# A change to a kernel

A Trainium2 kernel in raw Bass. Each change is traced through the code before it is run; then its result is given, and at the end why.

## The inputs

From the reference program:

~~~python
kernel_name = 'mk_perceiver_d1_seqx_r4_7af2ab'
~~~

The reference program's inputs, by name, type and shape:

~~~text
x: float32 [2, 256, 512]
ctx_1024: float32 [2, 4096, 256]
mask_BxS2_bf1: bool [2, 4096]
L0_xattn_Wq: float32 [512, 2048]
L0_xattn_Wk: float32 [256, 1024]
L0_xattn_Wv: float32 [256, 1024]
L0_xattn_Wo: float32 [2048, 512]
L0_attn_q_w: float32 [512, 512]
L0_attn_q_b: float32 [512]
L0_attn_k_w: float32 [512, 512]
L0_attn_k_b: float32 [512]
L0_attn_v_w: float32 [512, 512]
L0_attn_v_b: float32 [512]
L0_attn_o_w: float32 [512, 512]
L0_attn_o_b: float32 [512]
L0_ffn_gate_w: float32 [512, 8]
L0_ffn_w1: float32 [8, 512, 2048]
L0_ffn_b1: float32 [8, 2048]
L0_ffn_w2: float32 [8, 2048, 512]
L0_ffn_b2: float32 [8, 512]
L0_ffn_wd: float32 [8, 512, 32]
L0_ffn_wu: float32 [8, 32, 512]
L0_ffn_sw1: float32 [512, 2048]
L0_ffn_sb1: float32 [2048]
L0_ffn_sw2: float32 [2048, 512]
L0_ffn_sb2: float32 [512]
L0_ffn_swd: float32 [512, 32]
L0_ffn_swu: float32 [32, 512]
~~~

## The kernel

This version passes the check below. Parts that the changes do not touch are left out, as marked.

~~~python
import concourse.bass as bass
from concourse import mybir
from contextlib import ExitStack
F32 = mybir.dt.float32
F32R = mybir.dt.float32r
BF16 = mybir.dt.bfloat16
U8 = mybir.dt.uint8
U32 = mybir.dt.uint32
ACT = mybir.ActivationFunctionType
ALU = mybir.AluOpType
AX = mybir.AxisListType
P = 128
BANK = 512
B, TQ, D = 2, 256, 512
TT = B * TQ // P
RT = TQ // P
KC = D // P
# ... lines 18 to 28 left out
    def sb(self, name, shape, dt=F32):
        return self.ctx.enter_context(self.nc.sbuf_tensor(f"{self.tag}_{name}", shape, dt))
# ... lines 31 to 34 left out
class Chain:
    def __init__(self, eng, sem):
        self.eng, self.sem, self.n = eng, sem, 0
    def link(self, ins):
        self.n += 1
        ins.then_inc(self.sem, 1)
        self.eng.wait_ge(self.sem, self.n)
# ... lines 42 to 71 left out
    at = i * KC // RT * D + c % (KC // RT) * D
# ... lines 73 to 78 left out
def queries(nc, x, wq, ctx_in, q_dram, X, ident, prob):
# ... lines 80 to 82 left out
    with ExitStack() as ctx:
        t = Tensors(nc, ctx, "qry")
        ln = ln_scratch(t)
        xn = t.sb("xn", [P, TT, D])
        xh, xl = t.sb("xh", [P, KC, B * TQ], F32R), t.sb("xl", [P, KC, B * TQ], F32R)
# ... lines 88 to 91 left out
        x_ld, ident_ok, var_ready, root_ready, xn_ready = (t.sem(n) for n in ("x_ld", "ident_ok", "var_ready", "root_ready", "xn_ready"))
        xT_ps, xT_hi, xT_lo, w_hi, w_lo, q_ps, q_done, chain, ctx_ld = (
            t.sem(n) for n in ("xT_ps", "xT_hi", "xT_lo", "w_hi", "w_lo", "q_ps", "q_done", "chain", "ctx_ld"))
# ... lines 95 to 116 left out
        def _(v):
            ch = Chain(v, chain)
# ... lines 119 to 181 left out
def cross(nc, ctx_in, mask, wk, wv, wo, q_dram, v_dram, attn_w, X, ident, prob):
# ... lines 183 to 208 left out
        at = b * PER_BATCH + FIRST + (QT if b else 0)
# ... lines 210 to 218 left out
    with ExitStack() as ctx:
# ... lines 220 to 375 left out
        def _(pool):
# ... lines 377 to 379 left out
            def output_low(u):
                pool.wait_ge(s["w_hi"], wo_count(u))
                nc.gpsimd.tensor_tensor(wol[:, :, :], wo_sb[:, :, :], woh[:, :, :].bitcast(F32), ALU.subtract).then_inc(s["w_lo"], 1)
            def keys_low(u):
                pool.wait_ge(s["w_hi"], wk_count(u))
                nc.gpsimd.tensor_tensor(wl[:, :, :], wf[:, :, :], wh[:, :, :].bitcast(F32), ALU.subtract).then_inc(s["w_lo"], 1)
            def mask_bias(b):
                pool.wait_ge(s["mask_ld"], (b + 1) * 32)
                for n in range(MASKS):
                    k = S // MASKS
                    nc.gpsimd.tensor_scalar(maskb[:, n * k:(n + 1) * k], mask_u8[n // 2][:, n % 2 * k:(n % 2 + 1) * k],
                                            1.0, -NEG, ALU.subtract, ALU.mult).then_inc(s["mask_ok"], 1)
# ... lines 392 to 429 left out
        def _(act):
# ... lines 431 to 436 left out
            def pt_high(u, k):
# ... lines 438 to 440 left out
                act.activation(pth[:, k % PT, :], tp[k % PT][:, :], ACT.Copy).then_inc(s["pt_hi"], 1)
            def values_high(u, n):
# ... lines 443 to 445 left out
                act.activation(vh[:, n % VR, :, :], vraw[:, :, :], ACT.Copy).then_inc(s["v_hi"], 1)
            def keys_high(R, n, op):
                act.wait_ge(s["ring_full"], R + (k_at(n, op) + 1))
                act.activation(kh[:, n % KR, :], ring[k_at(n, op) % RING][:, :], ACT.Copy).then_inc(s["keys_hi"], 1)
            def keys_weight_high(u):
                act.wait_ge(s["wk_ld"], u * 16 + 16)
                act.activation(wh[:, :, :], wf[:, :, :], ACT.Copy).then_inc(s["w_hi"], 1)
            def query_high(u, R):
                act.wait_ge(s["q_ld"], u * 16 + 16)
                act.wait_ge(s["ring_full"], R)
                act.activation(qh[:, :, :], qf[:, :, :], ACT.Copy).then_inc(s["q_hi"], 1)
            def output_weight_high(u, done):
                act.wait_ge(s["wo_ld"], u * 16 + 16)
                act.wait_ge(s["ring_full"], done)
                act.activation(woh[:, :, :], wo_sb[:, :, :], ACT.Copy).then_inc(s["w_hi"], 1)
            def output_high(u):
                act.wait_ge(s["pv_done"], u * SCH + SCH)
                act.activation(oh, ov[:, :], ACT.Copy).then_inc(s["o_hi"], 1)
            def context_high(b, n, c):
                at = first_op(b) + ctx_at(n, c)
                act.wait_ge(s["ring_full"], first_base(b) + at + 1)
                act.activation(ctxh[:, c, n * BANK:(n + 1) * BANK], ring[at % RING][:, :], ACT.Copy).then_inc(s["keys_hi"], 1)
            def values_weight_high(b, quad):
# ... lines 469 to 471 left out
                act.activation(kh[:, quad * CC:(quad + 1) * CC, :], wv_raw(quad), ACT.Copy).then_inc(s["q_hi"], 1)
# ... lines 473 to 551 left out
        def _(v):
            def pt_low(u, k):
                v.wait_ge(s["pt_hi"], u * SCH + (k + 1))
                v.tensor_tensor(ptl[:, k % PT, :], tp[k % PT][:, :], pth[:, k % PT, :].bitcast(F32), ALU.subtract).then_inc(s["pt_lo"], 1)
            def keys_low(b, R, u, n, op):
                v.wait_ge(s["keys_hi"], k_count(b, u, n))
                v.tensor_tensor(kl[:, n % KR, :], ring[k_at(n, op) % RING][:, :], kh[:, n % KR, :].bitcast(F32), ALU.subtract).then_inc(s["ring_free"], 1)
            def scores_out(R, n, t, op):
                at = s_at(n, t, op)
                v.wait_ge(s["ring_full"], R + (at + 1))
                v.sem_inc(s["scores_seen"], 1)
                v.tensor_tensor_reduce(probs(t, n * BANK, (n + 1) * BANK), ring[at % RING][:, :], maskb[:, n * BANK:(n + 1) * BANK],
                                       op0=ALU.add, op1=ALU.max, scale=1.0, scalar=NEG, accum_out=mx[:, t, n:n + 1]).then_inc(s["ring_free"], 1)
            def maxima(R, op):
                v.wait_ge(s["ring_free"], R + (s_at(SB - 1, QT - 1, op) + 1))
                v.tensor_reduce(nmax[:, :], mx[:, :, :], op=ALU.max, axis=AX.X, negate=True).then_inc(s["max_ready"], 1)
            def inverse(u):
                v.wait_ge(s["p_ready"], u * (QT * SB) + QT * SB)
                v.tensor_reduce(rinv[:, :], rs[:, :, :], op=ALU.add, axis=AX.X).then_inc(s["inv_chain"], 1)
# ... lines 571 to 573 left out
                v.tensor_scalar(rinv[:, :], rinv[:, :], anyv[:, 0:1], None, ALU.mult).then_inc(s["inv_chain"], 1)
            def residual(b, R, at, t, u):
                if t == 0:
                    v.wait_ge(s["inv_chain"], u * 3 + 3)
                if t >= RT:
                    v.wait_ge(s["ring_free"], R + (at - RT + 1))
                v.wait_ge(s["ring_full"], R + (at + 1))
                w = X[:, b * RT + t % RT, :]
                v.scalar_tensor_tensor(w, ring[at % RING][:, :], rinv[:, t:t + 1], w, ALU.mult, ALU.add).then_inc(s["ring_free"], 1)
            def output_low(u):
                v.wait_ge(s["o_hi"], u + 1)
                v.tensor_tensor(ol, ov[:, :], oh.bitcast(F32), ALU.subtract).then_inc(s["o_lo"], 1)
            def query_low(b, u):
                v.wait_ge(s["q_hi"], q_count(b, u))
                v.tensor_tensor(ql[:, :, :], qf[:, :, :], qh[:, :, :].bitcast(F32), ALU.subtract).then_inc(s["q_lo"], 1)
            def context_low(b, n, c):
                at = first_op(b) + ctx_at(n, c)
                v.wait_ge(s["keys_hi"], ctx_count(b, n, c))
                v.tensor_tensor(ctxl[:, c, n * BANK:(n + 1) * BANK], ring[at % RING][:, :],
                                ctxh[:, c, n * BANK:(n + 1) * BANK].bitcast(F32), ALU.subtract).then_inc(s["ring_free"], 1)
            def values_weight_low(b, quad):
                v.wait_ge(s["q_hi"], wv_count(b, quad))
                v.tensor_tensor(kl[:, quad * CC:(quad + 1) * CC, :], wv_raw(quad), kh[:, quad * CC:(quad + 1) * CC, :].bitcast(F32),
                                ALU.subtract).then_inc(s["q_lo"], 1)
# ... lines 598 to 603 left out
            def any_valid(b):
                v.wait_ge(s["mask_ok"], (b + 1) * MASKS)
                for n in range(SB):
                    v.tensor_reduce(anyp[:, n:n + 1], maskb[:, n * BANK:(n + 1) * BANK], op=ALU.max, axis=AX.X).then_inc(s["any_chain"], 1)
                v.wait_ge(s["any_chain"], b * (SB + 2) + SB)
                v.tensor_reduce(anyv[:, :], anyp[:, :], op=ALU.max, axis=AX.X).then_inc(s["any_chain"], 1)
# ... lines 610 to 612 left out
            def first_part(b):
                u = b * HKV - 1
                R = first_base(b)
# ... lines 616 to 688 left out
        def _(pe):
# ... lines 690 to 726 left out
            def score(R, n, t, op):
# ... lines 728 to 731 left out
                rows = slice(t % RT * P, (t % RT + 1) * P)
# ... lines 733 to 819 left out
def selfattn(nc, a, X, ident, prob):
# ... lines 821 to 825 left out
    with ExitStack() as ctx:
        t = Tensors(nc, ctx, "att")
        ln = ln_scratch(t)
        xn = t.sb("xn", [P, TT, D])
        xh, xl = t.sb("xh", [P, KC, B * TQ], F32R), t.sb("xl", [P, KC, B * TQ], F32R)
# ... lines 831 to 847 left out
        bank = [t.ps(f"bank{i}") for i in range(8)]
        s_ps = (bank[0:1], bank[1:3])
        t_ps = (bank[3:4], bank[4:6])
# ... lines 851 to 861 left out
        def _(sp):
# ... lines 863 to 865 left out
            for i, n in enumerate(("v", "o")):
                sp.dma_start(vo_bias[:, i, :], a[f"L0_attn_{n}_b"].rearrange("(o d) -> o d", o=1).to_broadcast([P, D])).then_inc(s["vo_ld"], 16)
        @block.gpsimd
        def _(pool):
# ... lines 870 to 876 left out
            pool.wait_ge(s["xn_ready"], 1)
            nc.gpsimd.tensor_tensor(X[:, :, :], X[:, :, :], vo_bias[:, 1:2, :].to_broadcast([P, TT, D]), ALU.add).then_inc(s["xb_ok"], 1)
            def keys(n, it):
                nc.gpsimd.tensor_copy(ks[it][:, :], kT[:, bass.ds(n, 1), it * P:(it + 1) * P].rearrange("p o j -> p (o j)")).then_inc(s["ks_ok"], 1)
            def values(n, it, first):
                if not first:
                    pool.wait_ge(s["o_ps"], n * RT + (it - 1))
                    pool.sem_inc(s["pool_seen"], 1)
                nc.gpsimd.tensor_copy(vs[it][:, :, :], V[:, bass.ds(n, 1), 0:it + 1, :].rearrange("p o r j -> p (o r) j")).then_inc(s["vs_ok"], 1)
            def normalise(n, it):
                for hs, done in parts(n, it)[:1]:
                    pool.wait_ge(s["inv_ok"], done)
                    pool.sem_inc(s["pool_seen"], 1)
                    w = sc[it][:, hs, :]
                    nc.gpsimd.tensor_tensor(w, w, rsum[it][:, hs].unsqueeze(2).to_broadcast([P, HC // (it + 1), (it + 1) * P]), ALU.mult).then_inc(s["norm_ok"], 1)
# ... lines 892 to 910 left out
        def _(v):
            ch = Chain(v, s["chain"])
            def weight(i):
                w, c = i // KC, i % KC
                if w < 3:
                    v.wait_ge(s["wT_hi"], i + 1)
                    v.tensor_tensor(wTl[w][:, c, :], bank[i % 4][:, :], wTh[w][:, c, :].bitcast(F32), ALU.subtract).then_inc(s["wT_ok"], 1)
# ... lines 918 to 921 left out
            v.engine_nop().then_inc(s["xn_ready"], 1)
# ... lines 923 to 926 left out
            for c in range(KC):
                v.wait_ge(s["xT_hi"], c + 1)
                v.tensor_tensor(xl[:, c, :], bank[4 + c][:, :], xh[:, c, :].bitcast(F32), ALU.subtract).then_inc(s["xT_lo"], 1)
            v.wait_ge(s["bias_ok"], 1)
            v.wait_ge(s["consts"], 3)
# ... lines 932 to 940 left out
            def scores(n, it):
                J = (it + 1) * P
                for j, (hs, done) in enumerate(parts(n, it)):
                    v.wait_ge(s["s_ps"], done)
                    v.sem_inc(s["s_seen"], 1)
# ... lines 946 to 951 left out
                    v.tensor_scalar(nmax[it][:, hs], mx[it][:, hs], -1.0, None, ALU.mult).then_inc(s["max_ok"], 1)
            def inverse(n, it):
# ... lines 954 to 956 left out
                if it == 1:
                    v.wait_ge(s["inv_ok"], done)
                    w = sc[it][:, hs, :]
                    v.tensor_tensor(w, w, rsum[it][:, hs].unsqueeze(2).to_broadcast([P, HC // 2, 2 * P]), ALU.mult).then_inc(s["norm2_ok"], 1)
# ... lines 961 to 982 left out
            for i in range(TT):
                v.wait_ge(s["v_ps"], i + 1)
                v.tensor_tensor(V.rearrange("p (b c) r n -> p b r c n", b=B)[:, i // RT, i % RT], bank[4 + i][:, :].rearrange("p (c n) -> p c n", c=KC),
                                vo_bias[:, 0, :].rearrange("p (c n) -> p c n", c=KC), ALU.add).then_inc(s["v_ok"], 1)
# ... lines 987 to 992 left out
            for i in range(TT):
                v.wait_ge(s["out_ps"], i + 1)
                v.tensor_tensor(X[:, i, :], X[:, i, :], bank[i][:, :], ALU.add).then_inc(s["out_ok"], 1)
        @block.scalar
        def _(act):
            act.activation(ln["table"][:, :], ident[:, 0:1], ACT.Sqrt)
            act.wait_ge(s["var_ready"], 1)
            act.activation(ln["root"][:, :], ln["veps"][:, :], ACT.Sqrt).then_inc(s["root_ready"], 1)
            def weight(i):
                act.wait_ge(s["wT_ps"], i + 1)
                act.activation(wTh[i // KC][:, i % KC, :], bank[i % 4][:, :], ACT.Copy).then_inc(s["wT_hi"], 1)
            for i in range(2 * KC):
                weight(i)
            for c in range(KC):
                act.wait_ge(s["xT_ps"], c + 1)
                act.activation(xh[:, c, :], bank[4 + c][:, :], ACT.Copy).then_inc(s["xT_hi"], 1)
# ... lines 1009 to 1022 left out
            def turned(n, it):
                for j in range(it + 1):
                    act.wait_ge(s["t_ps"], n * BANKS + (it + j + 1))
                    act.activation(cT[it][:, j, :], t_ps[it][j][:, :], ACT.Copy).then_inc(s["cT_ok"], 1)
# ... lines 1027 to 1037 left out
        def _(pe):
# ... lines 1039 to 1050 left out
            pe.matmul(bank[4][:, 0:2 * KC], bias_rows[:, :], ident[0:2 * KC, 0:2 * KC], start=True, stop=True).then_inc(s["bias_ps"], 1)
            pe.wait_ge(s["xn_ready"], 1)
            pe.wait_ge(s["bias_ok"], 1)
            for c in range(KC):
                for i in range(TT):
                    m = pe.transpose(bank[4 + c][:, i * P:(i + 1) * P], xn[:, i, c * P:(c + 1) * P], ident[:, :])
                m.then_inc(s["xT_ps"], 1)
            pe.wait_ge(s["xT_lo"], KC)
# ... lines 1059 to 1075 left out
            def transposes(n, it, first):
# ... lines 1077 to 1079 left out
                for j in range(it + 1):
# ... lines 1081 to 1084 left out
                    m.then_inc(s["t_ps"], 1)
# ... lines 1086 to 1106 left out
            for i in range(TT):
                pe.wait_ge(s["k_ok"], i + 1)
                for n, (y, wt, c) in enumerate((y, wt, c) for y, wt in ((xl, wTh), (xh, wTl), (xh, wTh)) for c in range(KC)):
# ... lines 1110 to 1114 left out
            with pe.Fori(2, N - 1) as n:
                steps(n, False, False, False)
            steps(N - 1, False, False, True)
            values(N - 1, 1, False)
            for i in range(TT):
                pe.wait_ge(s["o_ok"], (i // RT + 1) * (U // B))
# ... lines 1121 to 1127 stand in the diff
    F = 4 * D
    FC = F // P
    R = 32
    STRIDE = 1024
    SB1 = E * KC
    PG = 4
# ... lines 1134 to 1139 stand in the diff
        w2_1 = t.sb("w2_1", [P, FC, D])
# ... lines 1141 to 1147 stand in the diff
        lg = t.sb("lg", [P, TT, E])
        small = t.sb("small", [P, TT])
        top, topp = t.sb("top", [P, TT, 8]), t.sb("topp", [P, TT, 8])
        topi, topf = t.sb("topi", [P, TT, 8], U32), t.sb("topf", [P, TT, 8])
        onehot = t.sb("onehot", [P, TT, K, E])
        cnt = t.sb("cnt", [P, TT, K, E])
        ids = t.sb("ids", [P, TT, K])
        tri, all1 = t.sb("tri", [P, P]), t.sb("all1", [P, P])
# ... lines 1156 to 1170 stand in the diff
        with ExitStack() as first:
            f = Tensors(nc, first, "sh")
            xn = f.sb("xn", [P, TT, D])
            xnT = f.sb("xnT", [P, KC, B * TQ])
            xTh, xTl = f.sb("xTh", [P, KC, B * TQ], F32R), f.sb("xTl", [P, KC, B * TQ], F32R)
            s1h, s1l = ([f.sb(f"{n}{i}", [P, KC, P], F32R) for i in range(2)] for n in ("s1h", "s1l"))
            s2h, s2l = ([f.sb(f"{n}{i}", [P, D], F32R) for i in range(2)] for n in ("s2h", "s2l"))
# ... lines 1178 to 1181 left out
        lgT = rows[0:E, 0, :]
        rS = bufT[0:R, 0, :, :].rearrange("p c n -> p (c n)")[:, 0:B * TQ]
        second = ctx.enter_context(ExitStack())
        f = Tensors(nc, second, "ex")
# ... lines 1186 to 1193 stand in the diff
            sp.dma_start(gate[:, :, :], a["L0_ffn_gate_w"].rearrange("(c p) e -> p c e", p=P)).then_inc(s["gate_ld"], 16)
            for g in range(FC // PG):
                w = slice(g * PG * P, (g + 1) * PG * P)
                sp.dma_start(w1[1][:, :, w], a["L0_ffn_sw1"][:, w].rearrange("(c p) n -> p c n", p=P)).then_inc(sw_ld[min(g, 2)], 16)
# ... lines 1198 to 1201 left out
            def expert_loads(e, i):
                for c in range(KC):
                    sp.dma_start(w1[i][:, c, :], a["L0_ffn_w1"][bass.ds(e, 1), c * P:(c + 1) * P, :].rearrange("o p n -> (o p) n")).then_inc(w1_ld[i], 16)
                sp.dma_start(wd[i][:, :, :], a["L0_ffn_wd"][bass.ds(e, 1), :, :].rearrange("o (c p) r -> p (o c) r", p=P)).then_inc(ad_ld[i], 16)
                sp.dma_start(wu[i][:, :], a["L0_ffn_wu"][bass.ds(e, 1), :, :].rearrange("o r n -> (o r) n")).then_inc(ad_ld[i], 16)
            def expert_loads2(e, i):
# ... lines 1208 to 1217 stand in the diff
            expert_loads(1, 1)
            expert_loads2(1, 1)
            with sp.Fori(0, (E - 2) // 2) as m:
                for q in range(2):
                    e = m * 2 + q
# ... lines 1223 to 1248 stand in the diff
            ln_vector(v, ch, X, xn, ln, s["root_ready"], s["var_ready"])
            v.engine_nop().then_inc(s["xn_ready"], 1)
            for c in range(KC):
                v.wait_ge(s["xT_ok"], c + 1)
                v.tensor_tensor(xTl[:, c, :], bank[c][:, :], xTh[:, c, :].bitcast(F32), ALU.subtract).then_inc(s["xT_lo"], 1)
            v.wait_ge(s["bT_ps"], 2)
            v.tensor_copy(b1_cols[:, :], bank[7][:, 0:P]).then_inc(s["bT_ok"], 1)
            v.tensor_copy(b_cols[:, :], bank[7][:, P:P + SB1 + FC]).then_inc(s["bT_ok"], 1)
            def first_low(n, q):
                v.wait_ge(s["s1_hi"], n + 1)
                v.tensor_tensor(s1l[q][:, :, :], w1[1][:, :, bass.ds(n * P, P)], s1h[q][:, :, :].bitcast(F32), ALU.subtract).then_inc(s["s1_lo"], 1)
            def second_low(n, q):
                v.wait_ge(s["s2_hi"], n + 1)
                v.tensor_tensor(s2l[q][:, :], w2[1][:, bass.ds(n, 1), :].rearrange("p o n -> p (o n)"), s2h[q][:, :].bitcast(F32), ALU.subtract).then_inc(s["s2_lo"], 1)
            def shared(n, q, left):
                v.wait_ge(s["sh_hi"], n + 1)
                v.tensor_tensor(hl[q][:, :], hf[q][:, :], hh[q][:, :].bitcast(F32), ALU.subtract).then_inc(s["sh_lo"], 1)
                if left > 2:
                    first_low(n + 2, q)
                if left > 1:
                    second_low(n + 1, 1 - q)
            first_low(0, 0)
            v.wait_ge(s["lgT_ps"], 1)
# ... lines 1272 to 1278 stand in the diff
            ch.link(v.tensor_tensor(lg[:, :, :], lg[:, :, :], small[:, :].unsqueeze(2).to_broadcast([P, TT, E]), ALU.subtract))
            ch.link(v.tensor_scalar(lg[:, :, :], lg[:, :, :], LOWEST, None, ALU.max))
            for i in range(TT):
                v.max(top[:, i, :], lg[:, i, :]).then_inc(s["chain"], 1)
            ch.n += TT
            v.wait_ge(s["chain"], ch.n)
# ... lines 1285 to 1287 left out
            ch.link(v.tensor_copy(topf[:, :, :], topi[:, :, :]))
            for i in range(TT):
                for k in range(K):
                    v.tensor_scalar(onehot[:, i, k, :], iota8[:, :], topf[:, i, k:k + 1], None, ALU.is_equal).then_inc(s["oh_ok"], 1)
# ... lines 1292 to 1294 left out
            ch.link(v.tensor_reduce(small[:, :], prob[:, :, :], op=ALU.add, axis=AX.X))
            ch.link(v.reciprocal(small[:, :], small[:, :]))
            ch.link(v.tensor_tensor(topp[:, :, :], topp[:, :, :], small[:, :].unsqueeze(2).to_broadcast([P, TT, 8]), ALU.mult))
            v.wait_ge(s["cnt_ps"], 1)
            ch.link(v.tensor_tensor(cnt[:, :, :, :].rearrange("p i k e -> p (i k e)"), bank[7][:, 0:TT * K * E],
                                    onehot[:, :, :, :].rearrange("p i k e -> p (i k e)"), ALU.mult))
            v.wait_ge(s["oh_ok"], TT * K)
# ... lines 1302 to 1331 stand in the diff
            v.wait_ge(s["rows_ok"], K)
            def turned(e):
# ... lines 1334 to 1368 stand in the diff
            r = s["rows_ld"]
            act.dma_start(b1_rows[:, :], a["L0_ffn_b1"].rearrange("e (c p) -> (e c) p", p=P)).then_inc(r, 16)
            act.dma_start(b_rows[0:SB1, :], a["L0_ffn_b2"].rearrange("e (c p) -> (e c) p", p=P)).then_inc(r, 16)
            act.dma_start(b_rows[SB1:SB1 + FC, :], a["L0_ffn_sb1"].rearrange("(c p) -> c p", p=P)).then_inc(r, 16)
            act.dma_start(sb2[:, :], a["L0_ffn_sb2"].rearrange("(o d) -> o d", o=1).to_broadcast([P, D])).then_inc(r, 16)
            act.wait_ge(s["var_ready"], 1)
            act.activation(ln["root"][:, :], ln["veps"][:, :], ACT.Sqrt).then_inc(s["root_ready"], 1)
            for c in range(KC):
                act.wait_ge(s["xT_ps"], c + 1)
                act.activation(xTh[:, c, :], bank[c][:, :], ACT.Copy)
                act.activation(xnT[:, c, :], bank[c][:, :], ACT.Copy).then_inc(s["xT_ok"], 1)
            def first_high(n, q, early):
                if not early:
                    act.wait_ge(s["sh_ps"], n - 1)
                act.activation(s1h[q][:, :, :], w1[1][:, :, bass.ds(n * P, P)], ACT.Copy).then_inc(s["s1_hi"], 1)
            def second_high(n, q, early):
                if not early:
                    act.wait_ge(s["s2_ps"], n - 1)
                act.activation(s2h[q][:, :], w2[1][:, bass.ds(n, 1), :].rearrange("p o n -> p (o n)"), ACT.Copy).then_inc(s["s2_hi"], 1)
            def shared(n, q, early, left):
# ... lines 1389 to 1391 left out
                act.activation(hf[q][:, :], h_ps[q][:, :], ACT.Gelu, bias=b_cols[:, bass.ds(SB1 + n, 1)]).then_inc(s["sh_ok"], 1)
# ... lines 1393 to 1395 left out
                act.activation(hh[q][:, :], hf[q][:, :], ACT.Copy).then_inc(s["sh_hi"], 1)
                if left > 2:
                    first_high(n + 2, q, False)
                if left > 1:
                    second_high(n + 1, 1 - q, n == 0 if early else False)
# ... lines 1401 to 1407 left out
            act.activation(topp[:, :, :], top[:, :, :], ACT.Exp).then_inc(s["exp_ok"], 1)
            act.wait_ge(s["bT_ok"], 2)
            for n in range(6):
                if n == 2:
                    act.wait_ge(sw_ld[1], 32)
                shared(n, n % 2, n < 2, FC - n)
# ... lines 1414 to 1459 stand in the diff
            for c in range(KC):
                for i in range(TT):
                    m = pe.transpose(bank[c][:, i * P:(i + 1) * P], xn[:, i, c * P:(c + 1) * P], ident[:, :])
                m.then_inc(s["xT_ps"], 1)
            pe.wait_ge(s["rows_ld"], 64)
            pe.transpose(bank[7][:, 0:P], b1_rows[:, :], ident[:, :]).then_inc(s["bT_ps"], 1)
            pe.transpose(bank[7][:, P:P + SB1 + FC], b_rows[:, :], ident[0:SB1 + FC, 0:SB1 + FC]).then_inc(s["bT_ps"], 1)
            pe.wait_ge(s["xT_ok"], KC)
            pe.wait_ge(s["gate_ld"], 16)
            for c in range(KC):
                m = pe.matmul(bank[6][0:E, :], gate[:, c, :], xnT[:, c, :], start=c == 0, stop=c == KC - 1)
            m.then_inc(s["lgT_ps"], 1)
            def shared_hidden(n, q, early=False):
                pe.wait_ge(s["s1_lo"], n + 1)
                if not early:
                    pe.wait_ge(s["sh_ok"], n - 1)
                for i, (w, y, c) in enumerate((w, y, c) for w, y in ((s1l, xTh), (s1h, xTl), (s1h, xTh)) for c in range(KC)):
                    m = pe.matmul(h_ps[q][:, :], w[q][:, c, :], y[:, c, :], start=i == 0, stop=i == 3 * KC - 1)
# ... lines 1478 to 1485 left out
            def id_rows(k):
                for i in range(TT):
                    m = pe.matmul(bank[7][:, i * P:(i + 1) * P], ids[:, i, k:k + 1].to_broadcast([P, P]), ident[:, :], start=True, stop=True)
                m.then_inc(s["rows_ps"], 1)
            pe.wait_ge(s["xT_lo"], KC)
            shared_hidden(0, 0, True)
            pe.wait_ge(s["bT_ok"], 2)
            pe.wait_ge(s["lgT_ok"], 1)
            for i in range(TT):
                m = pe.transpose(bank[7][:, LG_AT + i * E:LG_AT + (i + 1) * E], rows[0:E, 0, i * P:(i + 1) * P], ident[0:E, 0:E])
            m.then_inc(s["lg_ps"], 1)
            shared_hidden(1, 1, True)
            pe.wait_ge(s["sad_ld"], 48)
            for c in range(KC):
                m = pe.matmul(bank[6][0:R, :], wd[1][:, c, :], xnT[:, c, :], start=c == 0, stop=c == KC - 1)
            m.then_inc(s["sr_ps"], 1)
# ... lines 1502 to 1508 stand in the diff
                    m = pe.matmul(bank[7][:, i * K * E:(i + 1) * K * E], (tri if q == i else all1)[:, :], onehot[:, q, :, :].rearrange("p k e -> p (k e)"),
                                  start=q == 0, stop=q == i)
            m.then_inc(s["cnt_ps"], 1)
            for n in range(2, 6):
# ... lines 1513 to 1519 stand in the diff
                    id_rows(1)
            with pe.Fori(3, FC // 2 - 1) as m:
                for q in range(2):
                    shared_hidden(m * 2 + (q + 1), 1 - q)
                    shared_out(m * 2 + q, q)
            shared_hidden(FC - 1, 1)
            shared_out(FC - 2, 0)
            shared_out(FC - 1, 1)
# ... lines 1528 to 1564 stand in the diff
                    for q in range(2):
                        fc = 2 * n + q
                        for c in range(KC):
                            m = pe.matmul(h_ps[n % 2][:, q * SL:(q + 1) * SL], w1[i][:, c, fc * P:(fc + 1) * P], bufT[:, i, c, :], start=c == 0, stop=c == KC - 1)
                    m.then_inc(s["h_ps"], 1)
                for n in range(4):
                    layer1(n)
                if not first:
# ... lines 1573 to 1590 stand in the diff
                    if c % 2 == 0 and not first:
                        pe.wait_ge(s["y_ok"], e * 2 + c // 2 - 1)
                    o = y_ps[c // 2][:, c % 2 * SL:(c % 2 + 1) * SL]
                    for n in range(FC):
                        pe.matmul(o, w2[i][:, n, c * P:(c + 1) * P], hT[:, n, :], start=n == 0, stop=False)
# ... lines 1596 to 1621 stand in the diff
        ident = t.sb("ident", [P, P])
        with ExitStack() as three:
            prob = Tensors(nc, three, "crs").sb("prob", [P, RT, S])
            queries(nc, a["x"], a["L0_xattn_Wq"], a["ctx_1024"], q_dram, X, ident, prob)
# ... lines 1626 to 1632 stand in the diff
    from concourse import mybir as _mybir
    from concourse.bass_utils import run_bass_kernel_spmd as _run
    nc = _bacc.Bacc("TRN2", target_bir_lowering=False, num_devices=1)
    arrays, args = {}, {}
    for name, value in inputs.items():
# ... lines 1638 to 1641 left out
        args[name] = nc.dram_tensor(f"in_{name}", a.shape, _mybir.dt.from_np(a.dtype), kind="ExternalInput").ap()
    out = nc.dram_tensor("out_x", (B, TQ, D), _mybir.dt.float32, kind="ExternalOutput").ap()
# ... lines 1644 to 1646 left out
~~~

## The check

Each version is built for the chip and then run in the instruction-level simulator with its race detector on. The run must end, and the outputs must be finite and agree with the reference within bounds. A version can fail by a data race, a semaphore race, a deadlock, NaN or inf, wrong values, a read of memory that it has not written, or a refusal by the build. The simulator fills memory that was never written with NaN and refuses most reads of bytes that still belong to an earlier tile. The race detector takes semaphore waits and drains, with what follows from them, as order. Queue order serves between TensorE's matmuls and transposes, except in the row-tile case below; on another engine it does not order a compute instruction's write after an earlier compute instruction's read, whatever the distance. It also counts as data races, when nothing orders them, two engines on one PSUM bank and 32-partition quadrant, reads included; two matmuls from different row tiles of one tiling mode into one bank and quadrant; and two Pool instructions in which different Q7 cores both read or both write the same 16 partitions, the cores being counted from each operand's start partition. A wait on an engine's compute instruction covers its earlier compute instructions. Most reads of SBUF or PSUM bytes last written under another tensor's name are refused, padding included.

## Change 1, to the kernel above

~~~diff
--- before.py
+++ after.py
@@ -1121,7 +1121,7 @@
                 for c in range(KC):
                     m = pe.matmul(bank[i][:, :], oT[:, i // RT * KC + c, i % RT * P:(i % RT + 1) * P], woT[:, c, :], start=c == 0, stop=c == KC - 1)
                 m.then_inc(s["out_ps"], 1)
-def experts(nc, a, out, X, ident):
+def experts(nc, a, out, buf_dram, y_dram, X, ident):
     E, K = 8, 2
     CAP = int(B * TQ * 1.25 / E)
     SL = K * CAP
@@ -1134,6 +1134,7 @@
     LG_AT = 256
     OUT_ORDER = (2, 3, 0, 1)
     LOWEST = -87.5
+    NOWHERE = 65536.0
     with ExitStack() as ctx:
         t = Tensors(nc, ctx, "moe")
         w1 = [t.sb(f"w1_{i}", [P, KC, F]) for i in range(2)]
@@ -1141,7 +1142,9 @@
         wd = [t.sb(f"wd_{i}", [P, KC, R]) for i in range(2)]
         wu = [t.sb(f"wu_{i}", [R, D]) for i in range(2)]
         gate = t.sb("gate", [P, KC, E])
-        xh, xl = t.sb("xh", [P, TT, D], F32R), t.sb("xl", [P, TT, D], F32R)
+        xe = t.sb("xe", [CAP, 2, K, D])
+        at, far = t.sb("at", [P, TT, K]), t.sb("far", [P, TT, K])
+        idx = t.sb("idx", [P, TT, K], U32)
         sb2 = t.sb("sb2", [P, D])
         b1_cols, b_cols = t.sb("b1_cols", [P, P]), t.sb("b_cols", [P, SB1 + FC])
         prob = t.sb("prob", [P, TT, E])
@@ -1156,15 +1159,14 @@
         iota8, iotaS = t.sb("iota8", [P, E]), t.sb("iotaS", [P, CAP])
         ecol = t.sb("ecol", [P, E])
         rows = t.sb("rows", [CAP, K, B * TQ])
-        sel = t.sb("sel", [P, TT, 2 * SL], F32R)
         bufT = t.sb("bufT", [P, 2, KC, SL])
         rT = t.sb("rT", [R, SL])
         bank = [t.ps(f"bank{i}") for i in range(8)]
         h_ps, y_ps, t_ps, c_ps = bank[0:2], bank[2:4], bank[4:6], bank[6:8]
-        names = ("consts", "chain", "var_ready", "root_ready", "xn_ready", "rows_ld", "gate_ld", "xT_ps", "xT_ok", "xT_lo", "x_hi", "bT_ps", "bT_ok",
+        names = ("consts", "chain", "var_ready", "root_ready", "xn_ready", "rows_ld", "gate_ld", "xT_ps", "xT_ok", "xT_lo", "bT_ps", "bT_ok",
                  "lgT_ps", "lgT_ok", "lg_ps", "lm_ok", "exp_ok", "oh_ok", "cnt_ps", "ids_ok", "rows_ps", "rows_ok",
                  "s1_hi", "s1_lo", "s2_hi", "s2_lo", "sh_ps", "sh_ok", "sh_hi", "sh_lo", "s2_ps", "sad_ld", "sr_ps", "sr_ok", "so_ps", "so_ok",
-                 "sel_ok", "g_ps", "g_ok", "h_ps", "h_ok", "r_ps", "r_ok", "y_ps", "y_ok", "yt_ps", "yt_hi", "yt_lo", "comb_ok", "c_ps", "c_ok", "stored")
+                 "zeroed", "routed", "xe_ld", "g_ps", "g_ok", "h_ps", "h_ok", "r_ps", "y_ps", "y_ok", "yt_ps", "yt_hi", "yt_lo", "y_st", "c_ps", "c_ok", "stored")
         s = {n: t.sem(n) for n in names}
         w1_ld, w2_ld, ad_ld = ([t.sem(f"{n}{i}") for i in range(2)] for n in ("w1_ld", "w2_ld", "ad_ld"))
         sw_ld = [t.sem(f"sw_ld{i}") for i in range(3)]
@@ -1186,8 +1188,10 @@
         w2 = [f.sb("w2_0", [P, FC, D]), w2_1]
         hT = f.sb("hT", [P, FC, SL])
         yT = f.sb("yT", [P, KC, SL])
+        y_rows = f.sb("y_rows", [CAP, 2, K, D])
         yh, yl = f.sb("yh", [CAP, K, D], F32R), f.sb("yl", [CAP, K, D], F32R)
         comb = f.sb("comb", [CAP, K, B * TQ], F32R)
+        y_got = w1[(E - 2) % 2][:, :, :].rearrange("p c f -> p (c f)")[:, 0:TT * K * D].rearrange("p (i k d) -> p i k d", i=TT, k=K)
         block = ctx.enter_context(nc.Block())
         @block.sync
         def _(sp):
@@ -1208,10 +1212,21 @@
                 for c in range(4):
                     sp.dma_start(w2[i][:, c * 4:(c + 1) * 4, :],
                                  a["L0_ffn_w2"][bass.ds(e, 1), c * 4 * P:(c + 1) * 4 * P, :].rearrange("o (c p) n -> p (o c) n", p=P)).then_inc(w2_ld[i], 16)
+            def rows_load(e, q):
+                sp.dma_start(xe[:, q, :, :], buf_dram[bass.ds(e, 1), :, :, :].rearrange("o k s d -> s (o k) d")).then_inc(s["xe_ld"], 16)
+            def rows_store(e, q):
+                sp.wait_ge(s["yt_hi"], e * K + K)
+                sp.dma_start(y_dram[bass.ds(e, 1), :, :, :].rearrange("o k s d -> s (o k) d"), y_rows[:, q, :, :]).then_inc(s["y_st"], 16)
+            sp.wait_ge(s["consts"], 1)
+            for m in range(E // 2):
+                sp.dma_start(buf_dram[2 * m:2 * m + 2, :, :, :].rearrange("e k s d -> s (e k) d"), xe[:, :, :, :].rearrange("s q k d -> s (q k) d")).then_inc(s["zeroed"], 16)
             expert_loads(0, 0)
-            sp.wait_ge(s["x_hi"], 2)
+            sp.wait_ge(s["routed"], TT * K * 16)
+            rows_load(0, 0)
             sp.wait_ge(s["sh_ps"], FC)
             expert_loads2(0, 0)
+            sp.wait_ge(s["xe_ld"], 16)
+            rows_load(1, 1)
             sp.wait_ge(s["s1_lo"], FC)
             sp.wait_ge(s["s2_lo"], FC)
             sp.wait_ge(s["so_ps"], TT)
@@ -1223,26 +1238,44 @@
                     sp.wait_ge(s["y_ps"], e * 2 + 2)
                     expert_loads(e + 2, q)
                     expert_loads2(e + 2, q)
+                    rows_load(e + 2, q)
+                    rows_store(e, q)
+            rows_store(E - 2, 0)
             for i in range(TT):
-                sp.wait_ge(s["c_ok"], E * K * TT - TT + i + 1)
+                sp.wait_ge(s["c_ok"], K * TT - TT + i + 1)
                 sp.dma_start(out[i // RT, i % RT * P:(i % RT + 1) * P, :], X[:, i, :]).then_inc(s["stored"], 16)
             sp.wait_ge(s["stored"], TT * 16)
         @block.gpsimd
         def _(pool):
             c = s["consts"]
+            nc.gpsimd.memset(xe[:, :, :, :], 0.0).then_inc(c, 1)
             nc.gpsimd.memset(all1[:, :], 1.0).then_inc(c, 1)
             nc.gpsimd.memset(tri[:, :], 1.0).then_inc(c, 1)
             nc.gpsimd.iota(iota8[:, :], pattern=[[1, E]], base=0, channel_multiplier=0, allow_small_or_imprecise_dtypes=True).then_inc(c, 1)
             nc.gpsimd.iota(iotaS[:, :], pattern=[[1, CAP]], base=1, channel_multiplier=0, allow_small_or_imprecise_dtypes=True).then_inc(c, 1)
             nc.gpsimd.iota(ecol[:, :], pattern=[[STRIDE, E]], base=1, channel_multiplier=1, allow_small_or_imprecise_dtypes=True).then_inc(c, 1)
-            pool.wait_ge(c, 5)
+            pool.wait_ge(c, 6)
             nc.gpsimd.affine_select(out=tri[:, :], in_=tri[:, :], compare_op=ALU.is_ge, fill=0.0,
                                     base=0, pattern=[[1, P]], channel_multiplier=-1).then_inc(c, 1)
             pool.wait_ge(s["rows_ld"], 64)
             nc.gpsimd.tensor_scalar(sb2[:, :], sb2[:, :], 0.2, None, ALU.mult).then_inc(c, 1)
-            pool.wait_ge(c, 7)
+            pool.wait_ge(c, 8)
             pool.wait_ge(s["xn_ready"], 1)
             nc.gpsimd.tensor_tensor(X[:, :, :], X[:, :, :], sb2[:, :].unsqueeze(1).to_broadcast([P, TT, D]), ALU.add).then_inc(c, 1)
+            pool.wait_ge(s["zeroed"], E // 2 * 16)
+            pool.wait_ge(s["ids_ok"], K)
+            for i in range(TT):
+                for k in range(K):
+                    nc.gpsimd.indirect_dma_start(buf_dram[:, :, :, :].rearrange("e k s d -> (e k s) d"), bass.IndirectOffsetOnAxis(idx[:, i, k:k + 1], 0),
+                                                 xn[:, i, :], None, bounds_check=E * SL - 1, oob_is_err=False).then_inc(s["routed"], 16)
+            pool.wait_ge(s["y_ps"], (E - 2) * 2 + 2)
+            nc.gpsimd.memset(y_got, 0.0).then_inc(c, 1)
+            pool.wait_ge(c, 10)
+            pool.wait_ge(s["y_st"], E * 16)
+            for i in range(TT):
+                for k in range(K):
+                    nc.gpsimd.indirect_dma_start(y_got[:, i, k, :], None, y_dram[:, :, :, :].rearrange("e k s d -> (e k s) d"),
+                                                 bass.IndirectOffsetOnAxis(idx[:, i, k:k + 1], 0), bounds_check=(E - 1) * SL - 1, oob_is_err=False).then_inc(s["routed"], 16)
         @block.vector
         def _(v):
             ch = Chain(v, s["chain"])
@@ -1272,7 +1305,7 @@
             v.tensor_copy(lgT, bank[6][0:E, :]).then_inc(s["lgT_ok"], 1)
             first_low(1, 1)
             second_low(0, 0)
-            v.wait_ge(s["consts"], 6)
+            v.wait_ge(s["consts"], 7)
             v.wait_ge(s["lg_ps"], 1)
             ch.link(v.tensor_copy(lg[:, :, :], bank[7][:, LG_AT:LG_AT + TT * E].rearrange("p (i e) -> p i e", e=E)))
             ch.link(v.tensor_reduce(small[:, :], lg[:, :, :], op=ALU.max, axis=AX.X))
@@ -1302,30 +1335,26 @@
             v.tensor_reduce(ids[:, :, :].rearrange("p i k -> p (i k)"), cnt[:, :, :, :].rearrange("p i k e -> p (i k) e"), op=ALU.add, axis=AX.X).then_inc(s["chain"], 1)
             ch.n += 1
             v.wait_ge(s["chain"], ch.n)
+            ch.link(v.tensor_scalar(far[:, :, :], ids[:, :, :], CAP + 0.5, NOWHERE, ALU.is_gt, ALU.mult))
+            ch.link(v.scalar_tensor_tensor(at[:, :, :], topf[:, :, 0:K], float(SL), ids[:, :, :], ALU.mult, ALU.add))
+            ch.link(v.tensor_tensor(at[:, :, :], at[:, :, :], far[:, :, :], ALU.add))
+            for k in range(K):
+                v.tensor_scalar(idx[:, :, k], at[:, :, k], float(k * CAP - 1), None, ALU.add).then_inc(s["ids_ok"], 1)
             v.scalar_tensor_tensor(ids[:, :, :], topf[:, :, 0:K], float(STRIDE), ids[:, :, :], ALU.mult, ALU.add).then_inc(s["ids_ok"], 1)
-            def select(p):
-                for j, k, i in ((j, k, i) for j in range(2) for k in range(K) for i in range(TT)):
-                    at = j * SL + k * CAP
-                    m = v.tensor_scalar(sel[:, i, at:at + CAP], iotaS[:, :], cnt[:, i, k, bass.ds(p * 2 + j, 1)], None, ALU.is_equal)
-                m.then_inc(s["sel_ok"], 1)
             def combine(e):
                 for k in range(K):
-                    m = v.tensor_scalar(comb[:, k, :], rows[:, k, :], ecol[0:CAP, bass.ds(e, 1)], None, ALU.is_equal)
-                m.then_inc(s["comb_ok"], 1)
+                    v.tensor_scalar(comb[:, k, :], rows[:, k, :], ecol[0:CAP, e:e + 1], None, ALU.is_equal).then_inc(s["yt_lo"], 1)
             for n in range(2, 6):
                 shared(n, n % 2, FC - n)
                 if n >= 4:
                     v.wait_ge(s["rows_ps"], n - 3)
                     v.tensor_copy(rows[:, n - 4, :], bank[7][0:CAP, :]).then_inc(s["rows_ok"], 1)
-            v.wait_ge(s["x_hi"], 1)
-            v.tensor_tensor(xl[:, :, :], xn[:, :, :], xh[:, :, :].bitcast(F32), ALU.subtract).then_inc(s["x_hi"], 1)
             with v.Fori(3, FC // 2 - 1) as m:
                 for q in range(2):
                     shared(m * 2 + q, q, FC)
             shared(FC - 2, 0, 2)
             shared(FC - 1, 1, 1)
-            select(0)
-            v.wait_ge(s["consts"], 8)
+            v.wait_ge(s["consts"], 9)
             for n, i in enumerate(OUT_ORDER):
                 v.wait_ge(s["so_ps"], n + 1)
                 v.scalar_tensor_tensor(X[:, i, :], bank[2 + i][:, :], 0.2, X[:, i, :], ALU.mult, ALU.add).then_inc(s["so_ok"], 1)
@@ -1334,35 +1363,33 @@
                 for k in range(K):
                     v.wait_ge(s["yt_hi"], e * K + (k + 1))
                     v.tensor_tensor(yl[:, k, :], t_ps[k][0:CAP, :], yh[:, k, :].bitcast(F32), ALU.subtract).then_inc(s["yt_lo"], 1)
-            def residual(e):
+            def residual():
                 for k in range(K):
                     for i in range(TT):
                         n = k * TT + i
-                        v.wait_ge(s["c_ps"], e * (K * TT) + (n + 1))
+                        v.wait_ge(s["c_ps"], n + 1)
                         v.scalar_tensor_tensor(X[:, i, :], c_ps[n % 2][:, :], topp[:, i, k:k + 1], X[:, i, :], ALU.mult, ALU.add).then_inc(s["c_ok"], 1)
+            def residual_got():
+                v.wait_ge(s["routed"], 2 * TT * K * 16)
+                for k in range(K):
+                    for i in range(TT):
+                        v.scalar_tensor_tensor(X[:, i, :], y_got[:, i, k, :], topp[:, i, k:k + 1], X[:, i, :], ALU.mult, ALU.add).then_inc(s["chain"], 1)
+                    ch.n += TT
+                    v.wait_ge(s["chain"], ch.n)
             def biased(e):
                 for c in range(KC):
                     v.wait_ge(s["y_ps"], e * 2 + (c // 2 + 1))
                     m = v.tensor_scalar(yT[:, c, :], y_ps[c // 2][:, c % 2 * SL:(c % 2 + 1) * SL], b_cols[:, bass.ds(e * KC + c, 1)], None, ALU.add)
                     if c % 2:
                         m.then_inc(s["y_ok"], 1)
-            def expert(e, first, pair=None):
-                if pair is not None:
-                    v.wait_ge(s["g_ps"], pair * KC + KC)
-                    select(pair + 1)
-                if not first:
-                    turned(e - 1)
-                    residual(e - 1)
-                combine(e)
+            biased(0)
+            with v.Fori(1, E - 1) as e:
                 biased(e)
-            expert(0, True, 0)
-            with v.Fori(0, (E - 4) // 2) as m:
-                expert(m * 2 + 1, False)
-                expert(m * 2 + 2, False, m + 1)
-            for e in range(E - 3, E):
-                expert(e, False)
+            residual_got()
+            combine(E - 1)
+            biased(E - 1)
             turned(E - 1)
-            residual(E - 1)
+            residual()
         @block.scalar
         def _(act):
             act.activation(ln["table"][:, :], ident[:, 0:1], ACT.Sqrt)
@@ -1414,46 +1441,50 @@
                 if n == 0:
                     act.wait_ge(s["sr_ps"], 1)
                     act.activation(rS, bank[6][0:R, :], ACT.Gelu).then_inc(s["sr_ok"], 1)
-                if n == 4:
-                    act.activation(xh[:, :, :], xn[:, :, :], ACT.Copy).then_inc(s["x_hi"], 1)
             act.wait_ge(sw_ld[2], (FC // PG - 2) * 32)
             with act.Fori(3, FC // 2 - 1) as m:
                 for q in range(2):
                     shared(m * 2 + q, q, False, FC)
             shared(FC - 2, 0, False, 2)
             shared(FC - 1, 1, False, 1)
-            def gathered(p):
-                for c in range(KC):
-                    act.wait_ge(s["g_ps"], p * KC + (c + 1))
-                    act.activation(bufT[:, :, c, :], t_ps[c % 2][:, 0:2 * SL].rearrange("p (j n) -> p j n", j=2), ACT.Copy).then_inc(s["g_ok"], 1)
+            def fetched(e, j):
+                for m in range(2):
+                    act.wait_ge(s["g_ps"], e * 2 + (m + 1))
+                    act.activation(bufT[:, j, 2 * m:2 * m + 2, :], t_ps[m][:, 0:2 * SL].rearrange("p (c n) -> p c n", c=2), ACT.Copy).then_inc(s["g_ok"], 1)
             def hidden(e, n):
                 act.wait_ge(s["h_ps"], e * (FC // 2) + (n + 1))
                 for q in range(2):
                     m = act.activation(hT[:, 2 * n + q, :], h_ps[n % 2][:, q * SL:(q + 1) * SL], ACT.Gelu, bias=b1_cols[:, bass.ds(e * FC + (2 * n + q), 1)])
                 m.then_inc(s["h_ok"], 1)
-            def turned(e):
+            def turned(e, q):
+                act.wait_ge(s["y_st"], e * 16)
                 for k in range(K):
                     act.wait_ge(s["yt_ps"], e * K + (k + 1))
-                    act.activation(yh[:, k, :], t_ps[k][0:CAP, :], ACT.Copy).then_inc(s["yt_hi"], 1)
-            def expert(e, first, pair=None):
+                    act.activation(y_rows[:, q, k, :], t_ps[k][0:CAP, :], ACT.Copy).then_inc(s["yt_hi"], 1)
+            def expert(e, q, first=False, last=False):
                 for n in range(4):
                     hidden(e, n)
                 if not first:
-                    turned(e - 1)
+                    turned(e - 1, 1 - q)
                 hidden(e, 4)
                 act.wait_ge(s["r_ps"], e + 1)
-                act.activation(rT[:, :], bank[6][0:R, 0:SL], ACT.Gelu).then_inc(s["r_ok"], 1)
+                act.activation(rT[:, :], bank[6][0:R, 0:SL], ACT.Gelu)
                 for n in range(5, FC // 2):
                     hidden(e, n)
-                if pair is not None:
-                    gathered(pair + 1)
-            gathered(0)
-            expert(0, True)
-            with act.Fori(0, (E - 2) // 2) as m:
-                expert(m * 2 + 1, False, m)
-                expert(m * 2 + 2, False)
-            expert(E - 1, False)
-            turned(E - 1)
+                if not last:
+                    fetched(e + 1, 1 - q)
+            act.sem_inc(s["y_st"], 16)
+            fetched(0, 0)
+            expert(0, 0, first=True)
+            expert(1, 1)
+            with act.Fori(1, (E - 2) // 2) as m:
+                expert(m * 2, 0)
+                expert(m * 2 + 1, 1)
+            expert(E - 2, 0)
+            expert(E - 1, 1, last=True)
+            for k in range(K):
+                act.wait_ge(s["yt_ps"], (E - 1) * K + (k + 1))
+                act.activation(yh[:, k, :], t_ps[k][0:CAP, :], ACT.Copy).then_inc(s["yt_hi"], 1)
         @block.tensor
         def _(pe):
             pe.wait_ge(s["xn_ready"], 1)
@@ -1502,7 +1533,7 @@
             shared_out(0, 0, True)
             shared_hidden(2, 0)
             shared_out(1, 1)
-            pe.wait_ge(s["consts"], 6)
+            pe.wait_ge(s["consts"], 7)
             pe.wait_ge(s["oh_ok"], TT * K)
             for i in range(TT):
                 for q in range(i + 1):
@@ -1513,7 +1544,7 @@
                 shared_hidden(n + 1, (n + 1) % 2)
                 shared_out(n, n % 2)
                 if n == 3:
-                    pe.wait_ge(s["ids_ok"], 1)
+                    pe.wait_ge(s["ids_ok"], K + 1)
                     id_rows(0)
                 if n == 4:
                     pe.wait_ge(s["rows_ok"], 1)
@@ -1528,37 +1559,34 @@
             pe.wait_ge(s["sr_ok"], 1)
             for i in OUT_ORDER:
                 pe.matmul(bank[2 + i][:, :], rS[:, i * P:(i + 1) * P], wu[1][:, :], start=False, stop=True).then_inc(s["so_ps"], 1)
-            def gather(p):
-                pe.wait_ge(s["sel_ok"], p + 1)
-                for c in range(KC):
-                    if c >= 2:
-                        pe.wait_ge(s["g_ok"], p * KC + (c - 1))
-                    for i in range(TT):
-                        for part in (xl, xh):
-                            m = pe.matmul(t_ps[c % 2][:, 0:2 * SL], part[:, i, c * P:(c + 1) * P], sel[:, i, :],
-                                          start=i == 0 and part is xl, stop=i == TT - 1 and part is xh)
-                    m.then_inc(s["g_ps"], 1)
+            def fetch(e, j, early=False):
+                pe.wait_ge(s["xe_ld"], e * 16 + 16)
+                if not early:
+                    pe.wait_ge(s["yt_hi"], e * K - K)
+                for m in range(2):
+                    for c in range(2):
+                        for k in range(K):
+                            at = c * SL + k * CAP
+                            p = pe.transpose(t_ps[m][:, at:at + CAP], xe[:, j, k, (2 * m + c) * P:(2 * m + c + 1) * P], ident[0:CAP, 0:CAP])
+                    p.then_inc(s["g_ps"], 1)
             def turn(e):
                 pe.wait_ge(s["y_ok"], e * 2 + 2)
                 for k in range(K):
                     for c in range(KC):
                         m = pe.transpose(t_ps[k][0:CAP, c * P:(c + 1) * P], yT[:, c, k * CAP:(k + 1) * CAP], ident[:, :])
                     m.then_inc(s["yt_ps"], 1)
-            def scatter(e, first, start, stop):
-                if start == 0:
-                    pe.wait_ge(s["comb_ok"], e + 1)
-                    pe.wait_ge(s["yt_lo"], e * K + K)
-                for n in range(start, stop):
+            def scatter():
+                pe.wait_ge(s["yt_lo"], 2 * K)
+                for n in range(K * TT):
                     k, i = n // TT, n % TT
-                    if not (first and n < 2):
-                        pe.wait_ge(s["c_ok"], e * (K * TT) + (n - 1))
+                    if n >= 2:
+                        pe.wait_ge(s["c_ok"], n - 1)
                     for part in (yl, yh):
                         m = pe.matmul(c_ps[n % 2][:, :], comb[:, k, i * P:(i + 1) * P], part[:, k, :], start=part is yl, stop=part is yh)
                     m.then_inc(s["c_ps"], 1)
-            def expert(e, i, uses, before, pair=None):
-                first = before == 0
+            def expert(e, i, uses, first=False, last=False):
                 pe.wait_ge(w1_ld[i], uses * 64)
-                pe.wait_ge(s["g_ok"], uses * KC)
+                pe.wait_ge(s["g_ok"], e * 2 + 2)
                 def layer1(n):
                     if not (first and n < 2):
                         pe.wait_ge(s["h_ok"], e * (FC // 2) + (n - 1))
@@ -1573,18 +1601,13 @@
                     turn(e - 1)
                 layer1(4)
                 pe.wait_ge(ad_ld[i], uses * 32)
-                if before == 2:
-                    pe.wait_ge(s["c_ok"], (e - 1) * (K * TT))
                 for c in range(KC):
                     m = pe.matmul(bank[6][0:R, 0:SL], wd[i][:, c, :], bufT[:, i, c, :], start=c == 0, stop=c == KC - 1)
                 m.then_inc(s["r_ps"], 1)
                 for n in range(3):
                     layer1(5 + n)
-                    if not first:
-                        pe.wait_ge(s["r_ok"], e + 1)
-                        scatter(e - 1, before == 1, 2 * n, 2 * n + 2)
-                if pair is not None:
-                    gather(pair + 1)
+                if not last:
+                    fetch(e + 1, 1 - i, first)
                 pe.wait_ge(w2_ld[i], uses * 64)
                 pe.wait_ge(s["h_ok"], e * (FC // 2) + FC // 2)
                 for c in range(KC):
@@ -1596,26 +1619,24 @@
                     m = pe.matmul(o, wu[i][:, c * P:(c + 1) * P], rT[:, :], start=False, stop=True)
                     if c % 2:
                         m.then_inc(s["y_ps"], 1)
-                    if c == 0 and not first:
-                        scatter(e - 1, before == 1, 6, K * TT)
-            pe.wait_ge(s["x_hi"], 2)
             pe.wait_ge(s["rows_ok"], K)
             pe.wait_ge(s["so_ok"], 2)
-            gather(0)
+            fetch(0, 0, True)
             pe.wait_ge(s["so_ok"], TT)
             pe.wait_ge(s["sh_ok"], FC)
-            expert(0, 0, 1, 0)
-            expert(1, 1, 1, 1, 0)
-            with pe.Fori(0, (E - 4) // 2) as m:
-                expert(m * 2 + 2, 0, m + 2, 2)
-                expert(m * 2 + 3, 1, m + 2, 2, m + 1)
-            expert(E - 2, 0, E // 2, 2)
-            expert(E - 1, 1, E // 2, 2)
+            expert(0, 0, 1, first=True)
+            expert(1, 1, 1)
+            with pe.Fori(1, (E - 2) // 2) as m:
+                expert(m * 2, 0, m + 1)
+                expert(m * 2 + 1, 1, m + 1)
+            expert(E - 2, 0, E // 2)
+            expert(E - 1, 1, E // 2, last=True)
             turn(E - 1)
-            scatter(E - 1, False, 0, K * TT)
+            scatter()
 def perceiver(nc, a, out):
     q_dram = nc.dram_tensor("q_scratch", [H, HD, B * TQ], F32, kind="Internal").ap()
     v_dram = nc.dram_tensor("v_scratch", [B, HKV, P, SCH, HD], F32, kind="Internal").ap()
+    buf_dram, y_dram = (nc.dram_tensor(n, [e, 2, 80, D], F32, kind="Internal").ap() for n, e in (("buf_scratch", 8), ("y_scratch", 7)))
     with ExitStack() as ctx:
         t = Tensors(nc, ctx, "all")
         X = t.sb("X", [P, TT, D])
@@ -1626,7 +1647,7 @@
             cross(nc, a["ctx_1024"], a["mask_BxS2_bf1"], a["L0_xattn_Wk"], a["L0_xattn_Wv"], a["L0_xattn_Wo"], q_dram, v_dram,
                   [a[f"L0_attn_{n}_w"] for n in ("q", "k", "v")], X, ident, prob)
             selfattn(nc, a, X, ident, prob)
-        experts(nc, a, out, X, ident)
+        experts(nc, a, out, buf_dram, y_dram, X, ident)
 def kernel(**inputs):
     import numpy as _np
     import concourse.bacc as _bacc
~~~

### Trace

1. Hunks in order.
- Signature gains `buf_dram` and `y_dram`; `NOWHERE` is added.
- `xh`/`xl`/`sel` give way to `xe` [80,2,2,512], `at`, `far`, `idx`.
- Semaphores: `x_hi`, `sel_ok`, `r_ok`, `comb_ok` go; `zeroed`, `routed`, `xe_ld`, `y_st` come.
- `y_rows` is added, with `y_got` as a view of `w1[0]`.
- SP zeroes `buf_dram`, loads expert rows into `xe`, stores `y_rows`.
- Pool memsets `xe`, scatters `xn` by `idx`, memsets `y_got`, gathers from `y_dram`; `consts` counts shift by one.
- Vector makes `idx`, drops `select`, and combines only expert 7.
- Scalar gets `fetched` and a new `turned`, and adds 16 to `y_st`.
- PE transposes `xe` into banks 4 and 5 and scatters once.
- The caller makes the two DRAM tensors.

2. Sizes. CAP = int(512*1.25/8) = 80 and SL = 160. Permanent memory loses 8+8+5 KiB and gains 8 KiB plus small tiles; `second` gains 8 KiB for `y_rows`. The sum falls, so space is no concern. `y_got` needs 4096 floats of the 8192 in `w1_0`, under the same tensor name.

3. Do the index values hold? `at = topf*160 + ids`, plus 65536 where ids > 80.5, then `+ k*80 - 1`. The smallest is 0, the largest valid one 1279, and `bounds_check=E*SL - 1` is 1279. The U32 output never receives a negative number. Each `ch.link` orders far, at and the second at. `ids` is overwritten only after its two readers were linked. Pool waits `ids_ok` K = 2, covering both idx columns; PE waits K+1 for the rewritten `ids`. This closes.

4. `consts`: xe, all1, tri, iota8, iotaS, ecol make 6; affine 7; sb2 8; X 9; `y_got` 10. The waits 6, 7, 8, 9, 10 agree. SP's wait at 1 is for the `xe` memset, which is the first.

5. Is `buf_dram` fully written before it is read? Four zeroing DMAs of two experts each cover eight; Pool waits `E // 2 * 16` = 64, the total. The scatters raise `routed` to 128; SP waits 128 before `rows_load(0, 0)`. All eight must finish to reach 128, because the gathers come much later. The scatters have distinct slots, so overlapping rows do not arise. `xn` sits in the earlier scope, but SP passes `routed` before `expert_loads2(0, 0)` writes the overlay.

6. `xe_ld`: rows_load(0), then `sp.wait_ge(s["xe_ld"], 16)`, then rows_load(1). In the loop, `rows_load(e + 2, q)` follows `y_ps >= e*2+2`; PE's layer two of e follows `fetch(e + 1)`, which waited (e+2)*16. Loads through e+1 have therefore landed before load e+2 is issued, so one load is in flight and the count identifies it. The `xe` slot q was read by fetch(e), earlier on PE than that `y_ps`. This holds.

7. Banks 4 and 5. fetch(0) follows `so_ok` 2, which are the banks of outputs 2 and 3. fetch(e+1) waits `yt_hi >= e*K`, so turned(e-1) has emptied them. turn(e) runs in expert(e+1) after `g_ok >= (e+1)*2+2`. The transposes take 80-partition input with `ident[0:CAP, 0:CAP]` and write columns 0 to 319; `fetched` reads the same 320 as two c blocks. PE's program order protects the earlier bufT slot. The dropped `r_ok` is covered: PE waits all `h_ok` of e, and scalar issues the `rT` activation before hidden(e,5).

8. The new output path: how does `y_st` behave? Scalar: `act.sem_inc(s["y_st"], 16)`, later in `turned(e, q)`: `act.wait_ge(s["y_st"], e * 16)`, then it writes `y_rows[:, q, k, :]`. SP: `sp.wait_ge(s["yt_hi"], e * K + K)` then a store from `y_rows[:, q]` with `.then_inc(s["y_st"], 16)`.
- turned(0): wait 0, passes. turned(1): wait 16, met by the base.
- turned(2): wait 32, meaning base plus store 0, since slot 0 is rewritten.
- turned(4): wait 64, meaning base plus stores 0, 1, 2.
- turned(6): wait 96, base plus stores 0 to 4.
The totals are right if stores finish in order.

9. Can a later store be in flight at that wait? Store 1 is issued once `yt_hi >= 4`, i.e. after turned(1). turned(1) waited `y_st >= 16`, which says nothing about store 0. SP's path from store 0 to store 1 is `y_ps >= 4`, loads for expert 3, `rows_load(3)`, then the `yt_hi` wait; none of these waits on store 0. So stores 0 and 1 can be in flight together while scalar waits for 32.

10. Does the common SP queue save it? The Trainium skill's DMA page says completion is not FIFO per issuing engine, and that two in-flight DMAs sharing one semaphore can satisfy the earlier one's threshold with the later one's increments. So 32 can be met by 16 from the base, some from store 0 and some from store 1. The wait is met by different increments, and turned(2) may then overwrite `y_rows[:, 0]` while store 0 still reads it. In general turned(e) sees stores e-2 and e-1 both possibly unfinished, for e = 2 to 6. The load side has an explicit wait against exactly this (step 6); the store side has none.

11. Remaining places. Pool's `y_st >= 128` needs 16 + 7*16, all seven stores, so it is a total. The memset of `y_got` follows `y_ps` 14, after PE's last use of `w1[0]`; no load follows into it. Gathers skip indices above 1119, leaving zeros for expert 7, which goes through `comb`. `routed` 256 is a total.

12. Could anything hang? Vector stops at `residual_got` until `routed` 256, needing store 6, needing turned(6) in scalar's expert(7), needing turn(6) and biased(6), done already. PE's expert 7 asks at most `y_ok` 14, already given. `yt_lo` reaches 4 by two combs and two lows, matching `2 * K`. `c_ok` reaches 8 and SP waits 5 to 8. X's updates are chained between k = 0 and k = 1. No deadlock appears.

13. Weighing. Values, space and cycles close. The fault left is `y_st`: stores e-2 and e-1 share one semaphore without order between them while scalar's threshold counts only the earlier. Its consequence, an overwritten `y_rows` under a running store, is the data side of the same gap; the semaphore race is met at the wait itself, first in turned(2). The forecast is a semaphore race, with doubt only over whether the detector orders stores of one queue.

Verdict before the run: it fails with a semaphore race (chance of passing: 21 in 100).

### Result

The version passed the check. It also gave the right result on a Trainium2 chip.

## Why change 1 passed

A near version deadlocked:

~~~text
DeadlockException: Deadlock detected!
simulate(): machine quiescent with 5 timeline(s) still parked — deadlock:
  The program has branches, so an instruction said to be still to come may never run.
  Core 0: SP is stuck at I-11244 (DMACopy, kernel.py:1246): moe_c_ok (Sem244) is 8 and must be >= 61. Everything found on this core that adds to it has run; DVE I-11624 (TensorScalarPtr, kernel.py:1371) is the last in program order.
  Core 0: PE is stuck at I-13776 (EventSemaphore, just after kernel.py:1585): barrier_Pool_Activation_PE_DVE_SP_release (Sem97) is 0 and must be >= 1. PL I-13783 (EventSemaphore) would add 4, but comes 1 instruction after I-13782, where PL is stuck.
[cut]
~~~

From that version to this one:

~~~diff
--- before.py
+++ after.py
@@ -1243,5 +1243,5 @@
             rows_store(E - 2, 0)
             for i in range(TT):
-                sp.wait_ge(s["c_ok"], E * K * TT - TT + i + 1)
+                sp.wait_ge(s["c_ok"], K * TT - TT + i + 1)
                 sp.dma_start(out[i // RT, i % RT * P:(i % RT + 1) * P, :], X[:, i, :]).then_inc(s["stored"], 16)
             sp.wait_ge(s["stored"], TT * 16)
~~~

No deadlock arises, because the counter that releases the output is re-based to what still increments it. In this change only `residual()` adds to `c_ok`, K*TT = 8 in all; `residual_got()` adds to `chain`. SP waits `K * TT - TT + i + 1`, that is 5 to 8. Value 5+i is reached when k = 1 has been added for tile i, and `residual_got()` runs earlier on Vector with its own chain waits, so each `X[:, i, :]` is final before its store.

The near version kept `E * K * TT - TT + i + 1`. Its first value is 64-4+1 = 61, exactly the message's "is 8 and must be >= 61", with every increment already run. The rule comes from the code and the message: a wait above the sum of all increments never ends.

The place the forecast feared, `act.wait_ge(s["y_st"], e * 16)`, did not fail. By the code, store e-2 has landed before scalar reaches that wait. Scalar runs fetched(e+1) before turned(e), and PE's fetch(e+1) waits for the full `xe_ld` count of rows_load(e+1), which SP issues after store e-2. Both DMAs use all 16 engines, and an engine's increment lands only after its earlier writes. Which rule the detector applied, no run shows.

The trace in hindsight. The last sentence of step 9, the use of the page's rule in step 10 and the ranking in step 13 went wrong: store 0 has landed before scalar waits for 32. "The wait is met by different increments" was stated as fact, while step 13 itself doubted "whether the detector orders stores of one queue".

Two checks were skipped. The outermost dim of both sides is 80, so by the DMA page k = 16, and every store uses the same engines; an engine's increment lands after all that engine's earlier writes. And rows_load(e+1), also with an outermost dim of 80, is issued after store e-2, and scalar reaches turned(e) only after that load's full count. Together they exclude the mix that step 10 feared. The order rests on that load and not on `y_st` alone; one semaphore per slot would state it directly.

Step 12 closed the near version's fault correctly: "SP waits 5 to 8" against `c_ok` 8. The recounts in steps 2, 4, 7 and 11 hold.

To carry over. When a change removes most increments of a semaphore, recount every remaining wait against the new total. Where two DMAs of one queue share a semaphore, weigh a mix of their increments as possible, but first count the engines and look for a later DMA of that queue whose full count is awaited before the shared wait.
